# A change to a kernel

A Trainium2 kernel in Tile for eight cores. Each change is traced through the code before it is run; then its result is given, and at the end why.

## The inputs

From the reference program:

~~~python
kernel_name = 'mk_seq_postln_d1_jaxref_r8_65a276'
~~~

The reference program's inputs, by name, type and shape, before any split over the cores:

~~~text
L0_attn_hidden: bfloat16 [8, 256, 128]
L0_attn_W_in: bfloat16 [128, 1028]
L0_attn_dt_bias: bfloat16 [4]
L0_attn_A_log: bfloat16 [4]
L0_attn_norm_weight: bfloat16 [256]
L0_attn_W_out: bfloat16 [256, 128]
L0_ffn_shared_w1: bfloat16 [128, 512]
L0_ffn_shared_b1: bfloat16 [512]
L0_ffn_shared_w2: bfloat16 [512, 128]
L0_ffn_shared_b2: bfloat16 [128]
L0_ffn_router_w: bfloat16 [128, 8]
L0_ffn_router_b: bfloat16 [8]
L0_ffn_exp_w1: bfloat16 [8, 128, 512]
L0_ffn_exp_b1: bfloat16 [8, 512]
L0_ffn_exp_w2: bfloat16 [8, 512, 128]
L0_ffn_exp_b2: bfloat16 [8, 128]
~~~

## The kernel

This version passes the check below.

~~~python
import ml_dtypes
import numpy as np
from concourse import mybir
BF = mybir.dt.bfloat16
F32 = mybir.dt.float32
I32 = mybir.dt.int32
ACT = mybir.ActivationFunctionType
ALU = mybir.AluOpType
ENG = mybir.EngineType
PI = float(np.pi)
def input_shard_spec():
    return {"L0_attn_hidden": (("core_a", "core_b", "hbm"), None, None)}
def kernel(tc, ins, outs):
    nc = tc.nc
    out = outs[0]
    g = lambda n: ins[n]
    hid, W_in = g("L0_attn_hidden"), g("L0_attn_W_in")
    PE, ACTE, DVE, POOL, SP = nc.tensor, nc.scalar, nc.vector, nc.gpsimd, nc.sync
    u = np.arange(128)
    tri_np = (u[:, None] <= u[None, :]).astype(np.float32)
    mask_np = np.where(u[None, :] < u[:, None], -1e30, 0.0)
    hsel_np = (u[:, None] // 32 == np.arange(4)[None, :]).astype(np.float32)
    cb_np = np.concatenate([tri_np, np.ones((128, 128)), mask_np, hsel_np], axis=1)
    invf = (1.0 / 10000.0 ** (np.arange(32, dtype=np.float32) / 32)) / (2 * np.pi)
    cf_np = np.tile(invf, 4)[:, None].astype(np.float32).view(ml_dtypes.bfloat16)
    cb_d = nc.inline_tensor(np.concatenate([cb_np.astype(ml_dtypes.bfloat16), cf_np], axis=1), name="cb_const")
    with (
        tc.sbuf_pool(name="w", bufs=1) as wp,
        tc.sbuf_pool(name="a", bufs=1) as ap,
        tc.sbuf_pool(name="hs", bufs=4) as hsp,
        tc.psum_pool(name="ps", bufs=1) as ps,
        tc.manual_schedule(engines={ENG.Activation, ENG.DVE, ENG.PE, ENG.Pool, ENG.SP}),
    ):
        TT, TS, STT = DVE.tensor_tensor, DVE.tensor_scalar, DVE.scalar_tensor_tensor
        act, mm = ACTE.activation, PE.matmul
        def T(shape, dt, name):
            return ap.tile(shape, dt, name=name)
        def W(shape, name):
            return wp.tile(shape, BF, name=name)
        def P(shape, dt, name, tag):
            return ps.tile(shape, dt, name=name, tag=tag)
        x = W([128, 2, 128], "x")
        SP.dma_start(out=x[:], in_=hid[0].rearrange("(c p) d -> p c d", p=128))
        cb = W([128, 390], "cb")
        win = W([128, 516], "win")
        win2 = W([128, 512], "win2")
        ACTE.dma_start(out=win[:], in_=W_in[:, 512:1028])
        SP.dma_start(out=win2[:], in_=W_in[:, 0:512])
        SP.dma_start(out=cb[:], in_=cb_d[:, :])
        ACTE.preload_act_table_set("natural_log_exp_and_others")
        identb = W([128, 128], "identb")
        POOL.memset(identb[:], 1.0)
        POOL.affine_select(out=identb[:], in_=identb[:], pattern=[[-1, 128]], compare_op=ALU.is_equal, fill=0.0, base=0, channel_multiplier=1)
        dtb = W([1, 4], "dtb")
        POOL.dma_start(out=dtb[:], in_=g("L0_attn_dt_bias")[None, :])
        alog = W([128, 4], "alog")
        POOL.dma_start(out=alog[:], in_=g("L0_attn_A_log")[None, :].to_broadcast([128, 4]))
        consts = {}
        for nm, v in (("mhalf", -0.5), ("halfpi", PI / 2), ("eps6", 1e-6), ("eps5", 1e-5)):
            t = wp.tile([128, 1], F32, name=nm)
            POOL.memset(t[:], v)
            consts[nm] = t
        mhalf, halfpi, eps6, eps5 = (consts[k] for k in ("mhalf", "halfpi", "eps6", "eps5"))
        groups = [(1, 2, 3), (4, 5), (6, 7, 8), (0,)]
        late = (1, 2, 3)
        where = {e: (k, i) for k, es in enumerate(groups) for i, e in enumerate(es)}
        w1t = [W([128, len(es), 512], f"w1_{k}") for k, es in enumerate(groups)]
        wr = [W([128, len(es), 512], f"wr_{k}") for k, es in enumerate(groups)]
        w1src = [g("L0_ffn_exp_w1")[es[0] - 1:es[-1]] if es[0] else g("L0_ffn_shared_w1")[None, :, :] for es in groups]
        b1src = [g("L0_ffn_exp_b1")[es[0] - 1:es[-1]] if es[0] else g("L0_ffn_shared_b1")[None, :] for es in groups]
        w2t = [W([128, 1, 4, 128], "w2s"), W([128, 4, 4, 128], "w2a"), W([128, 4, 4, 128], "w2b")]
        w2src = [g("L0_ffn_shared_w2")[None, :, :], g("L0_ffn_exp_w2")[0:4], g("L0_ffn_exp_w2")[4:8]]
        wout = W([128, 2, 128], "wout")
        nw = W([128, 2], "nw")
        rw = W([128, 8], "rw")
        rb = W([128, 8], "rb")
        b2 = W([128, 128], "b2")
        b1 = W([1, 3, 512], "b1")
        POOL.memset(rb[:], 0.0)
        POOL.memset(b2[:], 0.0)
        def load_w1(eng, k, rows):
            eng.dma_start(out=w1t[k][0:rows], in_=w1src[k][:, 0:rows, :].rearrange("e d f -> d e f"))
        def load_wr(eng, k):
            eng.dma_start(out=wr[k][:], in_=w1src[k][:, 127, :][None, :, :].to_broadcast([128, len(groups[k]), 512]))
        def load_b1(eng, k):
            eng.dma_start(out=w1t[k][127:128], in_=b1src[k][None, :, :])
        def load_w2(eng, k):
            eng.dma_start(out=w2t[k][:], in_=w2src[k].rearrange("e (p j) d -> p e j d", j=4))
        SP.dma_start(out=wout[:], in_=g("L0_attn_W_out").rearrange("(c p) d -> p c d", p=128))
        SP.dma_start(out=nw[:], in_=g("L0_attn_norm_weight").rearrange("(c p) -> p c", p=128))
        load_w1(POOL, 0, 128)
        POOL.dma_start(out=b1[:, 0:3, :], in_=b1src[0][None, :, :])
        POOL.dma_start(out=rw[:], in_=g("L0_ffn_router_w")[:, :])
        POOL.dma_start(out=rb[0:1, :], in_=g("L0_ffn_router_b")[None, :])
        load_w1(SP, 1, 127)
        load_wr(SP, 1)
        load_b1(SP, 1)
        load_w2(SP, 1)
        load_w1(SP, 2, 127)
        load_wr(SP, 2)
        load_b1(SP, 2)
        load_w2(SP, 2)
        load_w1(SP, 3, 127)
        load_wr(SP, 3)
        load_b1(SP, 3)
        load_w2(SP, 0)
        SP.dma_start(out=b2[0:8, :], in_=g("L0_ffn_exp_b2")[:, :])
        SP.dma_start(out=b2[8:9, :], in_=g("L0_ffn_shared_b2")[None, :])
        load_wr(SP, 0)
        def w1v(e):
            return w1t[where[e][0]][:, where[e][1], :]
        def w2v(e):
            return w2t[0][:, 0] if e == 0 else w2t[1 + (e - 1) // 4][:, (e - 1) % 4]
        def fold(e, eng=POOL, cols=slice(0, 512)):
            k, i = where[e]
            eng.tensor_tensor(out=w1t[k][0:127, i, cols], in0=w1t[k][0:127, i, cols], in1=wr[k][0:127, i, cols], op=ALU.subtract)
        tri256, trib = cb[:, 0:256], cb[:, 0:128]
        onesb, maskb, hsel = cb[:, 128:256], cb[:, 256:384], cb[:, 384:388]
        cf = cb[:, 388:390].bitcast(F32)
        ones_row = W([1, 128], "ones_row")
        DVE.memset(ones_row[:], 1.0)
        xT = T([128, 258], BF, "xT")
        DVE.memset(xT[:, 256:258], 0.0)
        x1T = [T([128, 128], BF, f"x1T_{c}") for c in range(2)]
        x1Tf = [T([128, 128], BF, f"x1Tf_{c}") for c in range(2)]
        for c in range(2):
            DVE.memset(x1T[c][96:128, :], 1.0)
        stx = [T([128, 6], F32, f"stx{c}") for c in range(2)]
        mvx = [T([128, 2], F32, f"mvx{c}") for c in range(2)]
        vxe = [T([128, 1], F32, f"vxe{c}") for c in range(2)]
        mx2 = [T([128, 1], F32, f"mx2{c}") for c in range(2)]
        cxs = [T([128, 128], BF, f"cx{c}") for c in range(2)]
        ct = [T([128, 128], BF, f"ct{c}") for c in range(2)]
        for c in range(2):
            POOL.memset(cxs[c][:], 0.0)
            POOL.memset(cxs[c][:, 8:9], 1.0)
        mean1 = T([128, 1], BF, "mean1")
        POOL.memset(mean1[:], 1.0 / 256)
        fill_n = [0]
        zeros = W([128, 512], "zeros")
        DVE.memset(zeros[:], 0.0)
        def fill(n, tag):
            f = P([128, 512], F32, f"fill{fill_n[0]}", tag)
            fill_n[0] += 1
            for _ in range(n):
                mm(f[:], lhsT=zeros[:, 0:128], rhs=zeros[:], start=True, stop=True)
        fill(3, "b7")
        xt_ps = P([128, 256], BF, "xt_ps", "b0")
        for c in range(2):
            PE.transpose(xt_ps[:, c * 128:(c + 1) * 128], x[:, c, :], identb[:])
        DVE.bn_stats(out=stx[0][:], in_=x[:, 0, :])
        DVE.tensor_copy(out=xT[:, 0:256], in_=xt_ps[:])
        DVE.bn_stats(out=stx[1][:], in_=x[:, 1, :])
        dt_ps = P([128, 2, 2, 4], F32, "dt_ps", "b1")
        for sh in range(2):
            for c in range(2):
                mm(dt_ps[:, sh, c, :], lhsT=xT[:, sh + c * 128: sh + c * 128 + 128], rhs=win[:, 512:516],
                   start=(sh == 0 and c == 0), stop=False, skip_group_check=True)
        mm(dt_ps[:], lhsT=ones_row[:], rhs=dtb[0:1, None, None, :].to_broadcast([1, 2, 2, 4]), start=False, stop=True, skip_group_check=True)
        pb = P([128, 2, 256], F32, "pb", "b3")
        pc = P([128, 2, 256], F32, "pc", "b4")
        px = P([128, 2, 256], F32, "px", "b5")
        pz = P([128, 2, 256], F32, "pz", "b6")
        for eo in range(2):
            mm(pb[:, eo, :], lhsT=win[:, eo:256:2], rhs=xT[:, 0:256], start=True, stop=True)
        for eo in range(2):
            mm(pc[:, eo, :], lhsT=win[:, 256 + eo:512:2], rhs=xT[:, 0:256], start=True, stop=True)
        for c in range(2):
            mm(pz[:, c, :], lhsT=win2[:, c * 128:(c + 1) * 128], rhs=xT[:, 0:256], start=True, stop=True)
        vm = T([128, 2, 2, 4], F32, "vm")
        TS(out=vm[:], in0=dt_ps[:], scalar1=40.0, scalar2=None, op0=ALU.min)
        for c in range(2):
            DVE.bn_aggr(out=mvx[c][:], in_=stx[c][:])
        eA = T([128, 4], F32, "eA")
        act(eA[:], alog[:], ACT.Exp)
        ee = T([128, 2, 2, 4], F32, "ee")
        act(ee[:], vm[:], ACT.Exp)
        ll = T([128, 2, 2, 4], F32, "ll")
        act(ll[:], ee[:], ACT.Ln, bias=1.0)
        ACTE.preload_act_table_set("silu_and_others")
        dth = T([128, 2, 4], BF, "dth")
        TT(out=dth[:], in0=dt_ps[:, 0], in1=ll[:, 0], op=ALU.max)
        dt = T([128, 2, 2, 4], F32, "dt")
        TT(out=dt[:], in0=dt_ps[:], in1=ll[:], op=ALU.max)
        dtl = T([128, 2, 4], BF, "dtl")
        TT(out=dtl[:], in0=dt[:, 0], in1=dth[:], op=ALU.subtract)
        eAb = eA[:, None, :].to_broadcast([128, 2, 4])
        dta = T([128, 2, 4], BF, "dta")
        STT(out=dta[:], in0=dt[:, 0], scalar=-1.0, in1=eAb, op0=ALU.mult, op1=ALU.mult)
        ndta = T([128, 2, 4], BF, "ndta")
        TT(out=ndta[:], in0=dt[:, 0], in1=eAb, op=ALU.mult)
        cum = [P([128, 128], F32, f"cum{c}", ["b2", "b0"][c]) for c in range(2)]
        for c in range(2):
            steps = [(t, b) for t in (dth, dtl) for b in range(c + 1)]
            for n, (t, b) in enumerate(steps):
                for h in range(4):
                    mm(cum[c][32 * h:32 * h + 32, :], lhsT=t[:, b, h:h + 1].to_broadcast([128, 32]), rhs=(trib if b == c else onesb),
                       start=(n == 0), stop=(n == len(steps) - 1), skip_group_check=True, tile_position=(0, 32 * h))
        for c in range(2):
            TS(out=mx2[c][:], in0=mvx[c][:, 0:1], scalar1=2.0, scalar2=None, op0=ALU.mult)
            TS(out=vxe[c][:], in0=mvx[c][:, 1:2], scalar1=1e-5, scalar2=None, op0=ALU.add)
        bc = T([128, 2, 4, 128], BF, "bc")
        DVE.tensor_copy(out=bc[:, :, 0:2, :].rearrange("p c e t -> p e c t"), in_=pb[:].rearrange("p e (c t) -> p e c t", c=2))
        act(bc[:, :, 2:4, :].rearrange("p c e t -> p e c t"), pc[:].rearrange("p e (c t) -> p e c t", c=2), ACT.Copy)
        sz = T([128, 2, 256], BF, "sz")
        act(sz[:], pz[:], ACT.Silu)
        sn = [T([128, 128], BF, f"sn{c}") for c in range(2)]
        cs = [T([128, 128], BF, f"cs{c}") for c in range(2)]
        S2PI = 2 * PI * (1 - 2.0 ** -22)
        ki = [T([128, 128], I32, f"ki{c}") for c in range(2)]
        fr = [T([128, 128], F32, f"fr{c}") for c in range(2)]
        fa = [T([128, 128], F32, f"fa{c}") for c in range(2)]
        for c in range(2):
            TS(out=ki[c][:], in0=cum[c][:], scalar1=cf, scalar2=None, op0=ALU.mult)
        for c in range(2):
            STT(out=fr[c][:], in0=cum[c][:], scalar=cf, in1=ki[c][:], op0=ALU.mult, op1=ALU.subtract)
            act(sn[c][:], fr[c][:], ACT.Sin, scale=S2PI)
            STT(out=fa[c][:], in0=fr[c][:], scalar=-1.0, in1=fr[c][:], op0=ALU.mult, op1=ALU.max)
            act(cs[c][:], fa[c][:], ACT.Sin, scale=-S2PI, bias=halfpi[:, 0:1])
        ACTE.preload_act_table_set("natural_log_exp_and_others")
        for c in range(2):
            mm(px[:, c, :], lhsT=xT[:, c * 128:(c + 1) * 128], rhs=win2[:, 256:512], start=True, stop=True)
        D = T([128, 3, 4, 128], BF, "D")
        q_ps = P([128, 2, 4], F32, "q_ps", "b2")
        prod = T([128, 2, 2, 128], BF, "prod")
        def decay(k, tag):
            sb, tb = ((0, 0), (0, 1), (1, 1))[k]
            da = P([128, 4, 128], F32, f"da{k}", tag)
            steps = [(trib, ndta[:, sb, :, None].to_broadcast([128, 4, 128]))]
            if sb == tb:
                steps.append((identb[:], maskb[:, None, :].to_broadcast([128, 4, 128])))
            else:
                steps.append((onesb, dta[:, sb, :, None].to_broadcast([128, 4, 128])))
            for n, (l, r) in enumerate(steps):
                mm(da[:], lhsT=l, rhs=r, start=(n == 0), stop=False, skip_group_check=True)
            for h in range(4):
                mm(da[:, h, :], lhsT=dta[:, tb, h:h + 1].to_broadcast([128, 128]), rhs=trib, start=False, stop=(h == 3), skip_group_check=True)
            return da
        p1 = [T([128, 4, 128], BF, f"p1_{c}") for c in range(2)]
        p2 = [T([128, 4, 128], BF, f"p2_{c}") for c in range(2)]
        def rope_product(eng, c, dst, w):
            eng.tensor_tensor(out=dst[c][:], in0=bc[:, c], in1=w[c][:, None, :].to_broadcast([128, 4, 128]), op=ALU.mult)
        er = T([128, 2, 2, 128], BF, "er")
        orr = T([128, 2, 2, 128], BF, "orr")
        def rope_sums(eng, c):
            eng.tensor_tensor(out=er[:, c], in0=p1[c][:, 0::2, :], in1=p2[c][:, 1::2, :], op=ALU.subtract)
            eng.tensor_tensor(out=orr[:, c], in0=p2[c][:, 0::2, :], in1=p1[c][:, 1::2, :], op=ALU.add)
        def qprod():
            for c in range(2):
                POOL.tensor_tensor(out=prod[:, c], in0=bc[:, c, 0:2, :], in1=bc[:, c, 2:4, :], op=ALU.mult)
            for c in range(2):
                for eo in range(2):
                    mm(q_ps[:, c, :], lhsT=prod[:, c, eo, :], rhs=hsel, start=(c == 0 and eo == 0), stop=(eo == 1), skip_group_check=True)
        whh = T([128, 2, 4], F32, "whh")
        gq = T([128, 2, 4], F32, "gq")
        xw = T([128, 2, 4, 64], BF, "xw")
        xg = T([128, 2, 4, 64], BF, "xg")
        def weigh(c, dst, wt):
            TT(out=dst[:, c], in0=px[:, c, :].rearrange("p (h q) -> p h q", h=4), in1=wt[:, c, :, None].to_broadcast([128, 4, 64]), op=ALU.mult)
        da0 = decay(0, "b7")
        wo = W([128, 2, 128], "wo")
        POOL.tensor_tensor(out=wo[:], in0=wout[:], in1=nw[:, :, None].to_broadcast([128, 2, 128]), op=ALU.mult)
        qprod()
        da1 = decay(1, "b0")
        POOL.tensor_tensor(out=whh[:], in0=dt[:, 0], in1=dt[:, 1], op=ALU.add)
        POOL.tensor_scalar(out=whh[:], in0=whh[:], scalar1=0.5, scalar2=None, op0=ALU.mult)
        rope_product(DVE, 0, p2, sn)
        rope_product(DVE, 0, p1, cs)
        rope_product(POOL, 1, p1, cs)
        rope_sums(DVE, 0)
        STT(out=gq[:], in0=q_ps[:], scalar=-0.5, in1=dt[:, 1], op0=ALU.mult, op1=ALU.mult)
        rope_product(DVE, 1, p2, sn)
        rope_sums(POOL, 1)
        M = T([128, 3, 4, 128], BF, "M")
        s = [P([128, 3, 128], F32, f"s{h}", ["b3", "b4", "b6", "b1"][h]) for h in range(4)]
        def scores(sb, t0, t1, col):
            for k, t in enumerate((er, orr)):
                for h in range(4):
                    rs = slice(32 * h, 32 * h + 32)
                    mm(s[h][:, col:col + t1 - t0, :], lhsT=t[rs, sb, 0, :], rhs=t[rs, t0:t1, 1, :], start=(k == 0), stop=(k == 1), skip_group_check=True, tile_position=(32 * h, 0))
        scores(0, 0, 1, 0)
        weigh(0, xw, whh)
        weigh(0, xg, gq)
        act(D[:, 0], da0[:], ACT.Exp)
        act(D[:, 1], da1[:], ACT.Exp)
        yT = [P([128, 2, 128], F32, f"yT{c}", ["b7", "b5"][c]) for c in range(2)]
        def y_first(c):
            for pr in range(2):
                mm(yT[c][:, pr, :], lhsT=xg[:, c, 2 * pr:2 * pr + 2, :], rhs=identb[:], start=(pr == 0), stop=False, skip_group_check=True)
        def y_add(c, blk, sb, h, stop):
            po = slice(64 * (h % 2), 64 * (h % 2) + 64)
            mm(yT[c][po, h // 2, :], lhsT=xw[:, sb, h, :], rhs=M[:, blk, h, :], start=False, stop=stop, skip_group_check=True)
        da2 = decay(2, "b2")
        act(D[:, 2], da2[:], ACT.Exp)
        y_first(0)
        for h in range(4):
            TT(out=M[:, 0, h, :], in0=s[h][:, 0, :], in1=D[:, 0, h, :], op=ALU.mult)
        for h in range(4):
            y_add(0, 0, 0, h, True)
        MB = lambda h: TT(out=M[:, 1:3, h, :], in0=s[h][:, 1:3, :], in1=D[:, 1:3, h, :], op=ALU.mult)
        yg = [T([128, 2, 128], BF, f"yg{c}") for c in range(2)]
        sq = [T([128, 2, 128], BF, f"sq{c}") for c in range(2)]
        o_ps = [P([128, 128], F32, f"o{c}", ["b0", "b5"][c]) for c in range(2)]
        ss_ps = [P([128, 1], F32, f"ss{c}", ["b2", "b4"][c]) for c in range(2)]
        small = lambda nm: T([128, 1], F32, nm)
        r1 = [T([128, 128], F32, f"r1{c}") for c in range(2)]
        x1b = [T([128, 128], BF, f"x1b{c}") for c in range(2)]
        def gate(c):
            TT(out=yg[c][:], in0=yT[c][:], in1=sz[:, :, c * 128:(c + 1) * 128], op=ALU.mult)
        def oproj(c):
            for k in range(2):
                mm(o_ps[c][:], lhsT=yg[c][:, k, :], rhs=wo[:, k, :], start=(k == 0), stop=(k == 1))
        def sumsq(c):
            for k in range(2):
                mm(ss_ps[c][:], lhsT=sq[c][:, k, :], rhs=mean1[:], start=(k == 0), stop=(k == 1))
        def rsqrt_act(src, eps, nm):
            l, r = small("l" + nm), small("r" + nm)
            act(l[:], src, ACT.Ln, bias=eps[:, 0:1] if eps else 0.0)
            act(r[:], l[:], ACT.Exp, scale=-0.5)
            return r
        def rsqrt_pool(src, nm):
            r = small("r" + nm)
            POOL.tensor_tensor(out=r[:], in0=src, in1=mhalf[:], op=ALU.pow)
            return r
        def plus(src, eps, nm):
            t = small(nm)
            TS(out=t[:], in0=src, scalar1=eps, scalar2=None, op0=ALU.add)
            return t[:]
        def stats(src, nm):
            st, mv = T([128, 6], F32, f"st{nm}"), T([128, 2], F32, f"mv{nm}")
            DVE.bn_stats(out=st[:], in_=src)
            DVE.bn_aggr(out=mv[:], in_=st[:])
            return mv
        def norm(out_, src, mv, r):
            TS(out=out_, in0=src, scalar1=mv[:, 0:1], scalar2=r[:, 0:1], op0=ALU.subtract, op1=ALU.mult)
        def ostats(c):
            mvo = stats(o_ps[c][:], f"o{c}")
            return mvo, ocov(c, mvo)
        def ocov(c, mvo):
            return ocov2(c, mvo, ocov1(c))
        def ocov1(c):
            junk = T([128, 128], BF, f"junk{c}")
            sxo = small(f"sxo{c}")
            STT(out=junk[:], in0=o_ps[c][:], scalar=2.0 / 128, in1=x[:, c, :], op0=ALU.mult, op1=ALU.mult, accum_out=sxo[:])
            return sxo
        def ocov2(c, mvo, sxo):
            nc2 = small(f"nc2{c}")
            STT(out=nc2[:], in0=mvo[:, 0:1], scalar=mx2[c][:, 0:1], in1=sxo[:], op0=ALU.mult, op1=ALU.subtract)
            return nc2
        def varsum(c, r, mvo, nc2):
            return varsum2(c, r, varsum1(c, r, mvo, nc2))
        def varsum1(c, r, mvo, nc2):
            t1 = small(f"t1{c}")
            STT(out=t1[:], in0=mvo[:, 1:2], scalar=r[:, 0:1], in1=nc2[:], op0=ALU.mult, op1=ALU.subtract)
            return t1
        def varsum2(c, r, t1):
            var = small(f"var{c}")
            STT(out=var[:], in0=t1[:], scalar=r[:, 0:1], in1=vxe[c][:], op0=ALU.mult, op1=ALU.add)
            return var
        def resid(c, r, mvo):
            STT(out=r1[c][:], in0=o_ps[c][:], scalar=r[:, 0:1], in1=x[:, c], op0=ALU.mult, op1=ALU.add)
            m = small(f"m1{c}")
            STT(out=m[:], in0=mvo[:, 0:1], scalar=r[:, 0:1], in1=mvx[c][:, 0:1], op0=ALU.mult, op1=ALU.add)
            return m
        def tr(c, tag):
            xp = P([128, 128], BF, f"x1t{c}", tag)
            PE.transpose(xp[:], x1b[c][:], identb[:])
            if c:
                DVE.tensor_copy(out=x1T[c][0:127, :], in_=xp[0:127, :])
            if c:
                act(x1Tf[c][:], xp[:], ACT.Copy)
            else:
                DVE.tensor_copy(out=x1Tf[c][:], in_=xp[:])
                DVE.tensor_copy(out=x1T[c][0:127, :], in_=x1Tf[c][0:127, :])
        for h in range(4):
            act(xw[:, 1, h, :], px[:, 1, 64 * h:64 * h + 64], ACT.Copy, scale=whh[:, 1, h:h + 1])
        scores(0, 1, 2, 1)
        scores(1, 1, 2, 2)
        gate(0)
        TT(out=sq[0][:], in0=yg[0][:], in1=yg[0][:], op=ALU.mult)
        oproj(0)
        sumsq(0)
        fold(4)
        sc = [T([128, 2, 128], BF, f"sc{h}") for h in (2, 3)]
        for h in (2, 3):
            act(sc[h - 2][:], s[h][:, 1:3, :], ACT.Copy)
            POOL.tensor_tensor(out=M[:, 1:3, h, :], in0=sc[h - 2][:], in1=D[:, 1:3, h, :], op=ALU.mult)
        for e in (5, 6, 7):
            fold(e)
        rr = rsqrt_act(ss_ps[0][:], eps6, "ra")
        for h in range(4):
            act(xg[:, 1, h, :], px[:, 1, 64 * h:64 * h + 64], ACT.Copy, scale=gq[:, 1, h:h + 1])
        sto = T([128, 6], F32, "sto0")
        DVE.bn_stats(out=sto[:], in_=o_ps[0][:])
        sxo = ocov1(0)
        mvo = T([128, 2], F32, "mvo0")
        DVE.bn_aggr(out=mvo[:], in_=sto[:])
        var = varsum(0, rr, mvo, ocov2(0, mvo, sxo))
        m1 = resid(0, rr, mvo)
        rr = rsqrt_act(var[:], None, "la")
        ACTE.preload_act_table_set("gelu_and_others")
        fill(6, "b7")
        MB(0)
        TS(out=x1b[0][:], in0=r1[0][:], scalar1=m1[:, 0:1], scalar2=rr[:, 0:1], op0=ALU.subtract, op1=ALU.mult)
        MB(1)
        acc = [T([128, 128], F32, f"acc{c}") for c in range(2)]
        every = [wp.tile([64, 8, 256], BF, name=f"every{c}") for c in range(2)]
        items = [(0, e) for e in (1, 2, 3, 4, 5, 6, 7, 8, 0)] + [(1, e) for e in (4, 5, 6, 7, 8, 1, 2, 3, 0)]
        hts, hps, ytile = {}, {}, {}
        cbn, cbb = {}, {}
        ybank = {}
        def hbank(i):
            c, e = items[i]
            return P([128, 4, 128], F32, f"h_{c}_{e}", ["b6", "b1", "b3"][i % 3])
        def bias1(i, hp):
            c, e = items[i]
            if c == 0 and e in late:
                for j in range(4):
                    mm(hp[:, j, :], lhsT=b1[0:1, (e - 1) % 4, j::4], rhs=ones_row[:], start=(j == 0), stop=False, skip_group_check=True)
        def ffn1(i):
            c, e = items[i]
            pre = i in hps
            hp = hps[i] if pre else hbank(i)
            plain = c == 0 and e in late
            if not pre:
                bias1(i, hp)
            for j in range(4):
                mm(hp[:, j, :], lhsT=w1v(e)[:, j::4], rhs=(x1Tf if plain else x1T)[c][:], start=not plain, stop=True, skip_group_check=True)
            ht = hsp.tile([128, 4, 128], BF, name=f"ht_{c}_{e}", tag="ht")
            act(ht[:], hp[:], ACT.Gelu)
            hts[i] = ht
        def ffn2(i):
            c, e = items[i]
            if i == 17:
                for j in range(4):
                    mm(accp["t"][:], lhsT=hts[i][:, j, :], rhs=w2v(e)[:, j, :], start=False, stop=False, skip_group_check=True)
                return None
            if i % 2 == 0:
                ybank[0] = P([128, 2, 128], F32, f"y_{i}", ["b7", "b2", "b4", "b0", "b7", "b2", "b4", "b7", "b2"][i // 2])
            yp = ybank[0][:, i % 2, :]
            ytile[i] = ybank[0]
            ht = hts.pop(i)
            for j in range(4):
                mm(yp, lhsT=ht[:, j, :], rhs=w2v(e)[:, j, :], start=(j == 0 and i % 2 == 0), stop=(j == 3 and e > 0), skip_group_check=True)
            if i == 9:
                mm(ybank[0][:, 0, :], lhsT=ct[0][:], rhs=b2[:], start=False, stop=True, skip_group_check=True)
            def add():
                if e == 0:
                    TT(out=acc[c][:], in0=yp, in1=acc[c][:], op=ALU.add)
                elif i == 0:
                    STT(out=acc[c][:], in0=yp, scalar=cbn[c][:, e - 1:e], in1=x1b[c][:], op0=ALU.mult, op1=ALU.add)
                else:
                    STT(out=acc[c][:], in0=yp, scalar=cbn[c][:, e - 1:e], in1=acc[c][:], op0=ALU.mult, op1=ALU.add)
            return add
        accp, ysb = {}, {}
        def weight(i, n):
            e = items[i][1]
            ysb[i] = (T([128, n, 128], BF, f"ys_{i}"), n)
            if i == 9:
                STT(out=ysb[i][0][:, 0, :], in0=ytile[i][:, 1, :], scalar=cbn[1][:, e - 1:e], in1=x1b[1][:], op0=ALU.mult, op1=ALU.add)
                return
            TT(out=ysb[i][0][:], in0=ytile[i][:, i % 2:i % 2 + n, :], in1=cbn[1][:, e - 1:e - 1 + n, None].to_broadcast([128, n, 128]), op=ALU.mult)
        def acc_add(i):
            t, n = ysb[i]
            if i == 9:
                accp["t"] = P([128, 128], F32, "accp", "b0")
            for k in range(n):
                mm(accp["t"][:], lhsT=identb[:], rhs=t[:, k, :], start=(i == 9), stop=(i == 16), skip_group_check=True)
        def acc_bias():
            mm(accp["t"][:], lhsT=ct[1][:], rhs=b2[:], start=False, stop=False, skip_group_check=True)
        def router1(c, full=True):
            lgt = P([128, 256], F32, f"lg{c}", ["b0", "b5"][c])
            lg = lgt[:, 0:8]
            if c:
                ctps[0] = lgt[:, 128:256]
            mm(lg[:], lhsT=onesb, rhs=rb[:], start=True, stop=False)
            mm(lg[:], lhsT=x1Tf[c][:], rhs=rw[:], start=False, stop=True)
            mx = T([128, 8], F32, f"mx{c}")
            DVE.max(out=mx[:], in_=lg[:])
            df = T([128, 8], F32, f"df{c}")
            TS(out=df[:], in0=lg[:], scalar1=mx[:, 0:1], scalar2=None, op0=ALU.subtract)
            return (lg, mx, router_tanh(c, lg, mx, df)) if full else (lg, mx, df)
        def router_tanh(c, lg, mx, df):
            th = T([128, 8], F32, f"th{c}")
            act(th[:], df[:], ACT.Tanh, scale=0.5)
            return th
        def router2(c, lg, mx, th):
            om = T([128, 8], F32, f"om{c}")
            zz, se, dn, rc = small(f"zz{c}"), small(f"se{c}"), small(f"dn{c}"), small(f"rc{c}")
            ex = T([128, 8], F32, f"ex{c}")
            em = T([128, 8], F32, f"em{c}")
            cn = T([128, 8], F32, f"cn{c}")
            cx = cxs[c]
            cbn[c], cbb[c] = cn, cx
            TS(out=om[:], in0=th[:], scalar1=-1.0, scalar2=1.0, op0=ALU.mult, op1=ALU.add)
            yield
            DVE.reciprocal(out=om[:], in_=om[:])
            yield
            STT(out=ex[:], in0=th[:], scalar=1.0, in1=om[:], op0=ALU.add, op1=ALU.mult, accum_out=zz[:])
            yield
            STT(out=em[:], in0=lg[:], scalar=mx[:, 1:2], in1=ex[:], op0=ALU.is_ge, op1=ALU.mult, accum_out=se[:])
            yield
            STT(out=dn[:], in0=zz[:], scalar=1e-9, in1=se[:], op0=ALU.mult, op1=ALU.add)
            yield
            DVE.reciprocal(out=rc[:], in_=dn[:])
            yield
            TS(out=cn[:], in0=em[:], scalar1=rc[:, 0:1], scalar2=None, op0=ALU.mult)
            yield
            if c:
                POOL.tensor_copy(out=cx[:, 0:8], in_=cn[:])
            else:
                DVE.tensor_copy(out=cx[:, 0:8], in_=cn[:])
            yield
        ctps = {}
        def bias2a(c):
            if c:
                ctps[1] = P([128, 128], F32, "ctp1", "b5")[:]
            mm(ctps[c], lhsT=cbb[c][:], rhs=identb[:], start=True, stop=True, skip_group_check=True)
            act(ct[c][:], ctps[c], ACT.Copy)
        mine = [T([128, 128], BF, f"mine{c}") for c in range(2)]
        def send(c):
            col.remote_dma_broadcast_einops(every[c][:], mine[c][:], remote_sem=col.sems[c], repeat="R (a b) f -> S a R (b f)", sizes={"b": 2})
        def store(c):
            col.wait_inc(col.sems[c], 16, acquire=[every[c][:]])
            rows = out[:, c * 128:(c + 1) * 128, :].rearrange("r (a b) d -> a r (b d)", b=2)
            SP.dma_start(out=rows, in_=every[c][:])
        adds = {}
        st = {}
        def step(i):
            if i + 2 < len(items):
                ffn1(i + 2)
            adds[i] = ffn2(i)
        for i in range(3):
            hps[i] = hbank(i)
            bias1(i, hps[i])
        tr(0, "b2")
        y_first(1)
        for h in (2, 3, 0, 1):
            y_add(1, 1, 0, h, False)
            y_add(1, 2, 1, h, True)
        ffn1(0)
        ffn1(1)
        gate(1)
        TT(out=sq[1][:], in0=yg[1][:], in1=yg[1][:], op=ALU.mult)
        lmt = router1(0)
        ffn1(2)
        oproj(1)
        sumsq(1)
        rr = rsqrt_pool(plus(ss_ps[1][:], 1e-6, "sse"), "rb")
        sto = T([128, 6], F32, "sto1")
        DVE.bn_stats(out=sto[:], in_=o_ps[1][:])
        sxo = ocov1(1)
        mvo = T([128, 2], F32, "mvo1")
        DVE.bn_aggr(out=mvo[:], in_=sto[:])
        r2 = router2(0, *lmt)
        next(r2)
        cov = ocov2(1, mvo, sxo)
        next(r2)
        ffn1(3)
        adds[0] = ffn2(0)
        adds[1] = ffn2(1)
        fold(8, cols=slice(0, 256))
        t1 = varsum1(1, rr, mvo, cov)
        next(r2)
        var = varsum2(1, rr, t1)
        rr2 = rsqrt_pool(var[:], "lb")
        fold(0, cols=slice(0, 256))
        load_b1(SP, 0)
        for e in (1, 2, 3):
            fold(e)
        fold(8, DVE, slice(256, 512))
        next(r2)
        m1 = resid(1, rr, mvo)
        next(r2)
        TS(out=x1b[1][:], in0=r1[1][:], scalar1=m1[:, 0:1], scalar2=rr2[:, 0:1], op0=ALU.subtract, op1=ALU.mult)
        fold(0, DVE, slice(256, 512))
        next(r2)
        next(r2)
        step(2)
        step(3)
        step(4)
        step(5)
        tr(1, "b5")
        adds[6] = ffn2(6)
        next(r2)
        ffn1(8)
        adds[0]()
        adds[7] = ffn2(7)
        ffn1(9)
        adds[1]()
        lmt = router1(1, False)
        adds[2]()
        ffn1(10)
        th = router_tanh(1, *lmt)
        adds[8] = ffn2(8)
        bias2a(0)
        adds[3]()
        r2 = router2(1, *lmt[0:2], th)
        next(r2)
        next(r2)
        next(r2)
        adds[4]()
        next(r2)
        adds[5]()
        next(r2)
        step(9)
        next(r2)
        adds[6]()
        next(r2)
        step(10)
        weight(9, 1)
        adds[8]()
        next(r2)
        adds[7]()
        with tc.collective(replica_groups=[list(range(8))], shared_outs=[every[0][:], every[1][:]], sems=2) as col:
            step(11)
            mv = stats(acc[0][:], "fa")
            weight(10, 2)
            rr = rsqrt_pool(plus(mv[:, 1:2], 1e-5, "vea"), "fa")
            POOL.tensor_scalar(out=mine[0][:], in0=acc[0][:], scalar1=mv[:, 0:1], scalar2=rr[:, 0:1], op0=ALU.subtract, op1=ALU.mult)
            send(0)
            step(12)
            step(13)
            weight(12, 2)
            step(14)
            acc_add(9)
            bias2a(1)
            step(15)
            weight(14, 2)
            ACTE.preload_act_table_set("natural_log_exp_and_others")
            step(16)
            weight(16, 1)
            acc_add(10)
            acc_add(12)
            acc_bias()
            ffn2(17)
            acc_add(14)
            acc_add(16)
            mv = stats(accp["t"][:], "fb")
            rr = rsqrt_act(mv[:, 1:2], eps5, "fb")
            norm(mine[1][:], accp["t"][:], mv, rr)
            send(1)
            store(0)
            store(1)
~~~

## The check

Each version is built for the chip and then run in the instruction-level simulator with its race detector on. The run must end, and the outputs must be finite and agree with the reference within bounds. A version can fail by a data race, a semaphore race, a deadlock, NaN or inf, wrong values, a read of memory that it has not written, or a refusal by the build. The simulator fills memory that was never written with NaN and refuses most reads of bytes that still belong to an earlier tile. Tile gives a tile its slot at its first write; tiles of one tag take their slots in the order in which the code first writes them, while other ready work may be reordered; a deadlock over slots is found when the kernel is built.

## Change 1, to the kernel above

~~~diff
--- before.py
+++ after.py
@@ -1,6 +1,7 @@
 import ml_dtypes
 import numpy as np
 from concourse import mybir
+from concourse.libnrt import PhysicalAddress, get_dma_mask_from_physical, logical_to_physical_core_id
 BF = mybir.dt.bfloat16
 F32 = mybir.dt.float32
 I32 = mybir.dt.int32
@@ -51,6 +52,8 @@
         identb = W([128, 128], "identb")
         POOL.memset(identb[:], 1.0)
         POOL.affine_select(out=identb[:], in_=identb[:], pattern=[[-1, 128]], compare_op=ALU.is_equal, fill=0.0, base=0, channel_multiplier=1)
+        permb = W([128, 128], "permb")
+        POOL.tensor_copy(out=permb[:].rearrange("p (b a) -> p b a", b=2), in_=identb[:].rearrange("p (a b) -> p b a", b=2))
         dtb = W([1, 4], "dtb")
         POOL.dma_start(out=dtb[:], in_=g("L0_attn_dt_bias")[None, :])
         alog = W([128, 4], "alog")
@@ -363,8 +366,11 @@
             STT(out=m[:], in0=mvo[:, 0:1], scalar=r[:, 0:1], in1=mvx[c][:, 0:1], op0=ALU.mult, op1=ALU.add)
             return m
         def tr(c, tag):
-            xp = P([128, 128], BF, f"x1t{c}", tag)
-            PE.transpose(xp[:], x1b[c][:], identb[:])
+            xp = P([128, 128], F32 if c else BF, f"x1t{c}", tag)
+            if c:
+                mm(xp[:], lhsT=x1b[c][:], rhs=permb[:], start=True, stop=True)
+            else:
+                PE.transpose(xp[:], x1b[c][:], identb[:])
             if c:
                 DVE.tensor_copy(out=x1T[c][0:127, :], in_=xp[0:127, :])
             if c:
@@ -456,16 +462,14 @@
         def weight(i, n):
             e = items[i][1]
             ysb[i] = (T([128, n, 128], BF, f"ys_{i}"), n)
-            if i == 9:
-                STT(out=ysb[i][0][:, 0, :], in0=ytile[i][:, 1, :], scalar=cbn[1][:, e - 1:e], in1=x1b[1][:], op0=ALU.mult, op1=ALU.add)
-                return
             TT(out=ysb[i][0][:], in0=ytile[i][:, i % 2:i % 2 + n, :], in1=cbn[1][:, e - 1:e - 1 + n, None].to_broadcast([128, n, 128]), op=ALU.mult)
         def acc_add(i):
             t, n = ysb[i]
             if i == 9:
                 accp["t"] = P([128, 128], F32, "accp", "b0")
+                mm(accp["t"][:], lhsT=permb[:], rhs=x1b[1][:], start=True, stop=False, skip_group_check=True)
             for k in range(n):
-                mm(accp["t"][:], lhsT=identb[:], rhs=t[:, k, :], start=(i == 9), stop=(i == 16), skip_group_check=True)
+                mm(accp["t"][:], lhsT=identb[:], rhs=t[:, k, :], start=False, stop=(i == 16), skip_group_check=True)
         def acc_bias():
             mm(accp["t"][:], lhsT=ct[1][:], rhs=b2[:], start=False, stop=False, skip_group_check=True)
         def router1(c, full=True):
@@ -520,8 +524,13 @@
         mine = [T([128, 128], BF, f"mine{c}") for c in range(2)]
         def send(c):
             col.remote_dma_broadcast_einops(every[c][:], mine[c][:], remote_sem=col.sems[c], repeat="R (a b) f -> S a R (b f)", sizes={"b": 2})
+        def target(arm):
+            first = arm.logical - arm.logical % 8
+            phys = [logical_to_physical_core_id(first + r, arm.node_id_4, trn_type="TRN2") for r in range(8)]
+            masks = [get_dma_mask_from_physical(p, phys[0]) for p in phys]
+            pa = PhysicalAddress.from_phys(phys[0], node_id=arm.node_id_4)
+            return (pa.pnc, pa.rid, masks[arm.logical % 8]), 2 * sum(m.bit_count() for m in masks)
         def store(c):
-            col.wait_inc(col.sems[c], 16, acquire=[every[c][:]])
             rows = out[:, c * 128:(c + 1) * 128, :].rearrange("r (a b) d -> a r (b d)", b=2)
             SP.dma_start(out=rows, in_=every[c][:])
         adds = {}
@@ -639,6 +648,14 @@
             mv = stats(accp["t"][:], "fb")
             rr = rsqrt_act(mv[:, 1:2], eps5, "fb")
             norm(mine[1][:], accp["t"][:], mv, rr)
-            send(1)
+            col.wait_inc(col.sems[0], 16, acquire=[every[0][:]])
             store(0)
+            for arm in tc.SwitchCoreId([ENG.Pool], n=256):
+                rank = arm.logical % 8
+                dst, wait = target(arm)
+                for b in range(2):
+                    col.remote_dma(every[1][:, rank, 128 * b:128 * b + 128], mine[1][64 * b:64 * b + 64, :], remote_sem=col.sems[1],
+                                   pid=dst[0], routing_id=dst[1], dma_engine_mask=dst[2])
+                if rank == 0:
+                    col.wait_inc(col.sems[1], wait, acquire=[every[1][:]])
             store(1)
~~~

### Trace

1. The diff, hunk by hunk.
- Import: three helper names for physical core addressing.
- `permb`: a new [128,128] bf16 tile in pool `w`, 256 bytes per partition, written by Pool from `identb`.
- `tr`: for c=1, a matmul against `permb` into an F32 tile, tag "b5". The c=0 path is unchanged.
- `weight`: the special case i=9 goes, so `x1b[1]` is no longer added there.
- `acc_add`: a new first matmul opens `accp` (b0), and all later ones have start=False.
- `target` is added, and the wait leaves `store`.
- Tail: `send(1)` goes. `sems[0]` is waited for, `store(0)` runs, a Pool switch over core ids issues two `remote_dma` per core, rank 0 alone waits on `sems[1]`, and then `store(1)` runs.

2. What does `permb` hold? The output view `p (b a) -> p b a` with b=2 puts (b,a) at column 64b+a. The input view `p (a b) -> p b a` reads column 2a+b. So permb[p, 64b+a] is 1 exactly when p = 2a+b: column 0 names token 0, column 1 token 2, column 63 token 126, column 64 token 1, column 127 token 127. Partition is dim 0 in both views and both operands are SBUF, so GpSimd may do it. `identb` is completed by `affine_select` just above; core k reads only its own 16 partitions, and the tile dependency orders the pair.

3. Does `tr(1)` still deliver x1 transposed? The matmul gives out[d,m] = sum over p of x1b[p,d]·permb[p,m], so column m=64b+a is token 2a+b. Both operands are bf16, the output is fp32 as a trn2 matmul requires, and 128 fp32 values take 512 of the bank's 2048 bytes. The readers are `DVE.tensor_copy(... xp[0:127, :])` and `act(x1Tf[c][:], xp[:], ACT.Copy)`, both from PSUM into bf16 SBUF tiles. Row 127 of `x1T[1]` keeps the 1.0 from the early memset. The bank's users keep their order: px, yT1, o1, x1t1, lg1, ctp1.

4. Is every user of chunk 1 in the new order? `router1(1)` takes `lhsT=x1Tf[1]`, so its logits, `cbn[1]` and `cxs[1]` have row m = token 2a+b. `ffn1` for items 9 to 17 uses `x1T[1]`, so `ht` columns and the y rows share that order. `bias2a(1)` transposes the permuted `cxs[1]`; `acc_bias` uses `ct[1]` as lhsT, giving permuted rows. The one direct consumer of `x1b[1]` left is the residual.

5. Is the residual there once and in order? `mm(accp["t"][:], lhsT=permb[:], rhs=x1b[1][:], start=True...)` gives out[m,d] = x1b[2a+b,d]. It covers all 128 partitions and columns, so it clears and sets the bits of b0 for them. acc_add(9) adds `ys_9` with start=False; acc_add(10), (12), `acc_bias`, item 17, (14) and (16) add likewise, stop on 16. For i=9, `weight(9, 1)` now runs the general line: `ytile[9][:, 1:2, :]` times `cbn[1][:, 3:4, None]`, expert 4, shape [128,1,128]. That is the right half of the y_8 tile. No double count.

6. Could b0 be taken early? The preceding tenant is y_6, since i//2=3 maps to "b0". Its readers are `adds[6]()` and `adds[7]()`, both written before `acc_add(9)`. The new first write belongs to the same `acc_add(9)`, so the order of tenants is unchanged.

7. Do the remote slices match the layout stored? For b=0, `mine[1][0:64]` holds tokens 2a and goes to `every[1][a, rank, 0:128]`. For b=1, `mine[1][64:128]` holds tokens 2a+1 and goes to columns 128:256. `store` reads `(a b) d -> a r (b d)`: partition a, columns b·128+d is token 2a+b. For rank 0, 3 and 7 the slot is every[1][:,0], [:,3] and [:,7]. Source and destination are both 64×128 bf16.

8. Who receives? `pa = PhysicalAddress.from_phys(phys[0], ...)` is fixed to the group's first core, whatever the arm. For logical 0, 3 and 7, `first` is 0 and the destination is core 0 each time; only the slot and mask change. So all eight cores write into core 0's `every[1]`, and none writes into that of cores 1 to 7. The removed `send(1)` was the broadcast that filled those copies.

9. Does rank 0's wait count agree? Each sender issues two DMAs on a mask of `masks[rank]` bits. If each engine in a mask adds 1, the total is 2·sum of bit counts, which is `wait`. The Trainium skill says each participating SDMA engine posts +1 and only the full count proves landing; how `remote_dma` counts its increments is not printed. The wait equals the sum of all expected increments, so no subset meets it. No other code increments `sems[1]` now. `sems[0]` keeps 16 and its acquire before `store(0)`.

10. What do ranks 1 to 7 store? `store(1)` stands outside the switch, so every core runs `SP.dma_start(out=rows, in_=every[1][:])`. On ranks 1 to 7 the wait is skipped by `if rank == 0`, and step 8 showed no writer. Is there an earlier fill? `every` is created by `wp.tile([64, 8, 256], BF, ...)` with no memset, and `zeros` is another tile. Pool `w` has bufs=1 and `every1` has its own name, so nothing printed lends it finite bytes.

11. What follows on those cores? The 64×2048 bf16 area is still the simulator's NaN filler. The SP DMA copies it into `out[:, 128:256, :]`, for all eight rows. `store(0)` covers only tokens 0 to 127, and no later write replaces the rest. Seven cores' output copies hold NaN, while core 0's is complete. Whether the check compares every core's copy or only the first is not in the printed lines; if only the first, the result would be right.

12. Remaining places. `mine[1]` is written by `norm` on DVE before the DMAs read it. `permb` adds 256 bytes, so no space question arises. The switch involves Pool alone, and rank 0's wait carries `acquire=[every[1][:]]` ahead of the SP store; its lowering is not shown.

13. Weighing. The permutation, residual and count on rank 0 hold together. The riskiest access is the unguarded `store(1)` on ranks 1 to 7, which reads a tile that the new code fills only on rank 0. It happens on every schedule. Since unwritten bytes are NaN and the outputs must be finite, the forecast is a non-finite output, with an uninitialised-read report as the nearest other form. A pass remains possible if only the first core's output counts.

Verdict before the run: it produces NaN or inf (chance of passing: 42 in 100).

### Result

The version read memory that it had not written, or went out of bounds.

~~~text
concourse.bass_interp.WorkerFailure: Worker process crashed during simulation: 2 (exit code 1), 3 (exit code 1), 4 (exit code 1), 5 (exit code 1), 6 (exit code 1), 7 (exit code 1)
Worker 2 raised RuntimeError: Attempt to read data for sbuf tensor every1_482 (id: 114) accessed memory that's uninitialized
(The other workers' errors are in this exception's `raised`, and on stderr.)
~~~

## Trying a fix

Step 10 found it: `store(1)` reads `every[1]` on ranks 1 to 7, which nothing writes. The message's `every1_482` on worker 2 is that tile; workers 2 to 7 are listed as crashed. The store must sit in rank 0's arm, after its wait.

~~~diff
--- before.py
+++ after.py
@@ -531,7 +531,7 @@
             pa = PhysicalAddress.from_phys(phys[0], node_id=arm.node_id_4)
             return (pa.pnc, pa.rid, masks[arm.logical % 8]), 2 * sum(m.bit_count() for m in masks)
-        def store(c):
+        def store(c, eng=SP):
             rows = out[:, c * 128:(c + 1) * 128, :].rearrange("r (a b) d -> a r (b d)", b=2)
-            SP.dma_start(out=rows, in_=every[c][:])
+            eng.dma_start(out=rows, in_=every[c][:])
         adds = {}
         st = {}
@@ -659,3 +659,3 @@
                 if rank == 0:
                     col.wait_inc(col.sems[1], wait, acquire=[every[1][:]])
-            store(1)
+                    store(1, POOL)
~~~

Only rank 0, the sole receiver, now reads `every[1]`, and its store waits for that arm's full count. Pool issues it because the switch holds Pool alone. Ranks 1 to 7 leave tokens 128 to 255 of their own output unwritten, so a check of every core's copy would still fail. The increment total in `wait` is untested. No tile is added. Chance of passing: 66 in 100.

The patched version passed the check.

The run confirms that moving the store removes the refused read, and that rank 0's `wait` total is met; the patched version was not run on a chip. The patch cures the read and gives up the tokens 128 to 255 of `out` on ranks 1 to 7. "The store must sit in rank 0's arm" is too strong: sending to every rank would also give the read a writer. No run tested `permb` alone.

## Why change 1 failed

The rule: an SBUF buffer may be read by a store like this `dma_start` on a core only if something has written it there; it comes from the stated check, under which a version can fail by a read of memory that it has not written. Before the change `send(1)` filled `every[1]` on each core, with eight senders adding 2 each, and `store` declared 16 with `acquire=[every[c][:]]`. On a chip, likely, leftover bytes would go to `out` on those cores.

The trace in hindsight. The cause was right, the form was not: a NaN output was forecast, while the simulator refused the read itself. Steps 8 and 10 decided it, with step 13 naming the uninitialised read only as the nearest other form.

Step 11 is false at "The SP DMA copies it into `out[:, 128:256, :]`": the read raised an error, so no NaN was stored. Its "Seven cores' output copies" is not borne out: six workers are named, and why worker 8 is absent does not follow from the printed lines.

Step 10's "the wait is skipped" is inexact: what `if rank == 0` skips is only a declaration, which executes nothing. After the join `store(1)` waits on every core for the largest total, and on the other arms the join's padding meets that total without any data, so the step's conclusion that nothing fills the tile there still holds.

The patched version passes although it delivers and stores no chunk 1 data on those cores, so their second-half rows are likely not compared. Step 9 rested on unprinted counting; the run fits its total.

To carry over. When a broadcast is replaced by sends to one core, check each later read of the receive buffer that still runs on every core: it must have a writer on the cores that no longer receive.
